# A change to a kernel

A Trainium2 kernel in Tile for eight cores. Each change is traced through the code before it is run; then its result is given, and at the end why.

## The inputs

From the reference program:

~~~python
kernel_name = 'mk_xattn_ffn_d1_seqx_r4_301bf4'
~~~

The reference program's inputs, by name, type and shape, before any split over the cores:

~~~text
x: bfloat16 [4, 512, 512]
ctx_1024: bfloat16 [4, 512, 256]
L0_xattn_Wq: bfloat16 [128, 256]
L0_xattn_bq: bfloat16 [128]
L0_xattn_Wk: bfloat16 [128, 256]
L0_xattn_bk: bfloat16 [128]
L0_ffn_gate_w: bfloat16 [512, 1536]
L0_ffn_up_w: bfloat16 [512, 1536]
L0_ffn_down_w: bfloat16 [1536, 512]
L0_ffn_gate_scale: bfloat16 [1536]
L0_ffn_up_scale: bfloat16 [1536]
L0_ffn_down_scale: bfloat16 [512]
~~~

## The kernel

This version passes the check below.

~~~python
from concourse import mybir
from concourse.libnrt import (
    TRN2_NUM_CORES_PER_NODE,
    PhysicalAddress,
    get_dma_mask_from_physical,
    logical_to_physical_core_id,
)
from concourse.masks import make_identity
BF = mybir.dt.bfloat16
F32 = mybir.dt.float32
U16 = mybir.dt.uint16
ALU = mybir.AluOpType
ACTF = mybir.ActivationFunctionType
AX = mybir.AxisListType
ET = mybir.EngineType
GROUPS = [list(range(8))]
NODE = TRN2_NUM_CORES_PER_NODE
PIECES = [(0, 0, 256), (0, 256, 256), (1, 0, 256), (1, 256, 128), (1, 384, 128)]
def route_to_rank0(arm):
    rank = arm.logical % 8
    phys0 = logical_to_physical_core_id(arm.logical - rank, arm.node_id_4, trn_type="TRN2")
    return rank, PhysicalAddress.from_phys(phys0), get_dma_mask_from_physical(arm.pa.phys, phys0)
def input_shard_spec():
    ab = ("core_a", "core_b")
    return {
        "x": (ab, "hbm", None),
        "ctx_1024": (ab, None, None),
        "L0_ffn_gate_w": (ab, "hbm"),
        "L0_ffn_up_w": (ab, "hbm"),
        "L0_ffn_down_w": (ab, "hbm"),
    }
def kernel(tc, ins, outs):
    nc = tc.nc
    out = outs[0]
    x_d, ctx_d = ins["x"], ins["ctx_1024"]
    gw_d, uw_d, dw_d = ins["L0_ffn_gate_w"], ins["L0_ffn_up_w"], ins["L0_ffn_down_w"]
    v, a, g, pe = nc.vector, nc.scalar, nc.gpsimd, nc.tensor
    with tc.sbuf_pool(name="sb", bufs=1) as sb, tc.psum_pool(name="ps", bufs=1) as ps, tc.manual_schedule(
        engines={ET.PE, ET.DVE, ET.Activation, ET.Pool, ET.SP}
    ):
        def S(shape, dt, name):
            return sb.tile(shape, dt, name=name)
        def P(shape, dt, tag, bufs):
            return ps.tile(shape, dt, tag=tag, bufs=bufs, name="ps_" + tag)
        ctx_sb = S([128, 4, 256], BF, "ctx_sb")
        wqk_sb = S([128, 2, 256], BF, "wqk_sb")
        bqk = S([1, 2, 128], BF, "bqk")
        ones = S([1, 1], BF, "ones")
        rows = S([24, 128], BF, "rows")
        x_sb = S([128, 2, 512], BF, "x_sb")
        gw = S([128, 768], BF, "gw")
        uw = S([128, 768], BF, "uw")
        dw = S([128, 3, 256], BF, "dw")
        dsc = S([128, 512], BF, "dsc")
        ident = S([128, 128], BF, "ident")
        mhalf = S([128, 1], F32, "mhalf")
        warm = S([128, 512], BF, "warm")
        order = [(0, 0), (1, 0), (0, 1), (1, 1), (0, 2), (1, 2), (2, 0), (2, 1), (2, 2)]
        mine = [[S([128, 256], BF, f"m{w}{c}") for c in range(3)] for w in range(3)]
        allw = [[S([128, 8, 256], BF, f"aw{w}{c}") for c in range(3)] for w in range(3)]
        oall = [S([128, 7, n], BF, f"oa{q}") for q, (_, _, n) in enumerate(PIECES)]
        ob = [S([128, n], BF, f"ob{q}") for q, (_, _, n) in enumerate(PIECES)]
        cc_cm = tc.collective(
            replica_groups=GROUPS,
            sems=9 + len(PIECES),
            shared_outs=[allw[w][c][:] for w, c in order] + [o[:] for o in oall],
        )
        cc = cc_cm.__enter__()
        inc = [0]
        def send(i, dst, src):
            inc[0] = cc.remote_dma_broadcast_einops(dst[:], src[:], remote_sem=cc.sems[i], repeat="R p f -> S p R f")
        def send_w(i):
            w, c = order[i]
            send(i, allw[w][c], mine[w][c])
        ctx_v = ctx_d[0].rearrange("(k p) c -> p k c", p=128)
        rowv = lambda name: ins[name].rearrange("(o d) -> o d", o=1)
        nc.sync.dma_start(out=ctx_sb[:, 0:2, :], in_=ctx_v[:, 0:2, :])
        nc.sync.dma_start(out=wqk_sb[:, 1, :], in_=ins["L0_xattn_Wk"][:, :])
        nc.sync.dma_start(out=ctx_sb[:, 2:4, :], in_=ctx_v[:, 2:4, :])
        nc.sync.dma_start(out=wqk_sb[:, 0, :], in_=ins["L0_xattn_Wq"][:, :])
        for j in range(2):
            nc.sync.dma_start(out=x_sb[:, j, :], in_=x_d[0, j * 128:(j + 1) * 128, :])
        nc.sync.dma_start(out=gw[:, 0:256], in_=gw_d[:, 0:256])
        nc.sync.dma_start(out=uw[:, 0:256], in_=uw_d[:, 0:256])
        nc.sync.dma_start(out=gw[:, 256:768], in_=gw_d[:, 256:768])
        nc.sync.dma_start(out=uw[:, 256:768], in_=uw_d[:, 256:768])
        nc.sync.dma_start(out=dw[:], in_=dw_d.rearrange("(k p) c -> p k c", p=128))
        v.memset(warm[:], 0.0)
        v.memset(ones[:], 1.0)
        g.dma_start(out=bqk[:, 1, :], in_=rowv("L0_xattn_bk"))
        make_identity(nc, ident[:])
        g.memset(mhalf[:], -0.5)
        g.dma_start(out=rows[0:12, :], in_=ins["L0_ffn_gate_scale"].rearrange("(o d) -> o d", d=128))
        g.dma_start(out=rows[12:24, :], in_=ins["L0_ffn_up_scale"].rearrange("(o d) -> o d", d=128))
        g.dma_start(
            out=dsc[:], in_=ins["L0_ffn_down_scale"].rearrange("(o d) -> o d", o=1).broadcast_to([128, 512])
        )
        edum = S([1, 1], F32, "edum")
        a.activation(out=edum[:], in_=warm[0:1, 0:1], func=ACTF.Exp)
        a.dma_start(out=bqk[:, 0, :], in_=rowv("L0_xattn_bq"))
        def warmup(n, cols=128, tag="x", bufs=4):
            wps = P([128, 512], F32, tag, bufs)
            for _ in range(n):
                pe.matmul(wps[:, 0:cols], lhsT=warm[:, 0:128], rhs=warm[:, 0:cols], start=True, stop=True)
        warmup(4, 512, "t", 2)
        ex = [S([128, 768], BF, f"ex{w}") for w in range(3)]
        wfull = (gw[:], uw[:], dw[:].rearrange("p k c -> p (k c)"))
        def quant_exp(w, c0, c1):
            cs = slice(c0 * 256, c1 * 256)
            v.tensor_scalar(out=ex[w][:, cs].bitcast(U16), in0=wfull[w][:, cs].bitcast(U16), scalar1=0x7F80, scalar2=None, op0=ALU.bitwise_and)
            v.tensor_scalar(out=ex[w][:, cs], in0=ex[w][:, cs], scalar1=2.0 ** -6, scalar2=24.0, op0=ALU.max, op1=ALU.mult)
        def quant_round(eng, w, c):
            t = sb.tile([128, 256], BF, tag="qt", bufs=3, name="qt")
            e = ex[w][:, c * 256:(c + 1) * 256]
            eng.tensor_tensor(out=t[:], in0=wfull[w][:, c * 256:(c + 1) * 256], in1=e, op=ALU.add)
            eng.tensor_tensor(out=mine[w][c][:], in0=t[:], in1=e, op=ALU.subtract)
        def stats_rstd(mv, name):
            rstd = S([128, 1], F32, name)
            v.tensor_scalar(out=mv[:, 1:2], in0=mv[:, 1:2], scalar1=1e-5, scalar2=None, op0=ALU.add)
            g.tensor_tensor(out=rstd[:], in0=mv[:, 1:2], in1=mhalf[:], op=ALU.pow)
            return rstd
        st1 = S([128, 2, 6], F32, "st1")
        mv1 = [S([128, 2], F32, f"mv1{j}") for j in range(2)]
        rst1 = []
        xn = S([128, 2, 512], BF, "xn")
        def ln1_stats(j):
            v.bn_stats(out=st1[:, j, :], in_=x_sb[:, j, :])
        def ln1_aggr(j):
            v.bn_aggr(out=mv1[j][:], in_=st1[:, j, :])
            rst1.append(stats_rstd(mv1[j], f"rstd1{j}"))
        ctxT = S([128, 2, 512], BF, "ctxT")
        wT = S([128, 2, 2, 128], BF, "wT")
        qkT = S([128, 2, 512], BF, "qkT")
        bqf = S([128, 2], F32, "bqf")
        copy = lambda eng: v.tensor_copy if eng == 0 else a.copy
        def ctx_T(h, eng):
            p = P([128, 2, 256], BF, "t", 2)
            for nk in range(2):
                for ck in range(2):
                    pe.transpose(p[:, ck, nk * 128:(nk + 1) * 128], ctx_sb[:, 2 * h + nk, ck * 128:(ck + 1) * 128], ident[:])
            copy(eng)(out=ctxT[:, :, h * 256:(h + 1) * 256], in_=p[:])
        def w_T(w, eng):
            p = P([128, 2, 128], BF, "a", 2)
            for ck in range(2):
                pe.transpose(p[:, ck, :], wqk_sb[:, w, ck * 128:(ck + 1) * 128], ident[:])
            copy(eng)(out=wT[:, w, :, :], in_=p[:])
        def proj(w, h):
            p = P([128, 256], F32, "x", 4)
            for ck in range(2):
                pe.matmul(p[:], lhsT=wT[:, w, ck, :], rhs=ctxT[:, ck, h * 256:(h + 1) * 256], start=ck == 0, stop=ck == 1)
            return p
        def proj_ev(p, w, h, eng):
            o = qkT[:, w, h * 256:(h + 1) * 256]
            if eng == 0:
                v.tensor_scalar(out=o, in0=p[:], scalar1=bqf[:, w:w + 1], scalar2=None, op0=ALU.add)
            else:
                a.activation(out=o, in_=p[:], func=ACTF.Identity, bias=bqf[:, w:w + 1])
        ctx_T(0, 0)
        w_T(1, 1)
        ctx_T(1, 0)
        w_T(0, 1)
        warmup(1, 256)
        bps = P([128, 2], F32, "t", 2)
        for w in (1, 0):
            pe.matmul(bps[:, w:w + 1], lhsT=bqk[:, w, :], rhs=ones[:], start=True, stop=True)
        v.tensor_copy(out=bqf[:], in_=bps[:])
        ln1_stats(0)
        ln1_stats(1)
        k0 = proj(1, 0)
        k1 = proj(1, 1)
        q0 = proj(0, 0)
        q1 = proj(0, 1)
        proj_ev(k0, 1, 0, 1)
        proj_ev(k1, 1, 1, 0)
        proj_ev(q0, 0, 0, 1)
        proj_ev(q1, 0, 1, 0)
        attnT = S([128, 4, 512], BF, "attnT")
        xnT = S([128, 4, 256], BF, "xnT")
        eng_e = {}
        e_s = {}
        def energy(mt):
            p = P([128, 512], F32, *(("a", 2) if mt < 2 else ("x", 4)))
            pe.matmul(p[:], lhsT=qkT[:, 0, mt * 128:(mt + 1) * 128], rhs=qkT[:, 1, :], start=True, stop=True)
            eng_e[mt] = p
        def rowmax(mt):
            nmax = S([128, 1], F32, f"nmax{mt}")
            v.tensor_reduce(out=nmax[:], in_=eng_e[mt][:], axis=AX.X, op=ALU.max, negate=True)
            e = S([128, 512], BF, f"e{mt}")
            ssum = S([128, 1], F32, f"ssum{mt}")
            a.activation(out=e[:], in_=eng_e[mt][:], func=ACTF.Exp, bias=nmax[:], accum_out=ssum[:])
            e_s[mt] = (e, ssum)
        rs_s = [S([128, 1], F32, f"rs{mt}") for mt in range(4)]
        def recip(mt):
            v.reciprocal(out=rs_s[mt][:], in_=e_s[mt][1][:])
        def norm(mt):
            e, ssum = e_s[mt]
            en = S([128, 512], BF, f"en{mt}")
            v.tensor_scalar(out=en[:], in0=e[:], scalar1=rs_s[mt][:], scalar2=None, op0=ALU.mult)
            p = P([128, 4, 128], BF, "a" if mt == 2 else "t", 2)
            for nk in range(4):
                pe.transpose(p[:, nk, :], en[:, nk * 128:(nk + 1) * 128], ident[:])
            return p
        def evac(mt, p, eng):
            copy(eng)(out=attnT[:, :, mt * 128:(mt + 1) * 128], in_=p[:])
        x2p = [[None, None], [None, None]]
        def residual(j, hh):
            x2p[j][hh] = P([128, 256], F32, "x", 4)
            pe.matmul(x2p[j][hh][:], lhsT=ident[:], rhs=x_sb[:, j, hh * 256:(hh + 1) * 256], start=True, stop=False)
        def xm(j, mt):
            for nk in range(4):
                pe.matmul(
                    x2p[j][mt // 2][:, (mt % 2) * 128:(mt % 2 + 1) * 128], lhsT=xnT[:, nk, j * 128:(j + 1) * 128],
                    rhs=attnT[:, nk, mt * 128:(mt + 1) * 128], start=False, stop=(mt % 2 == 1 and nk == 3),
                )
        xn = S([128, 2, 512], BF, "xn")
        def ln1_norm(j):
            v.tensor_scalar(out=xn[:, j, :], in0=x_sb[:, j, :], scalar1=mv1[j][:, 0:1], scalar2=rst1[j][:], op0=ALU.subtract, op1=ALU.mult)
        def xn_T(j):
            p = P([128, 4, 128], BF, "a", 2)
            for nk in range(4):
                pe.transpose(p[:, nk, :], xn[:, j, nk * 128:(nk + 1) * 128], ident[:])
            a.copy(out=xnT[:, :, j * 128:(j + 1) * 128], in_=p[:])
        st2 = S([128, 2, 2, 6], F32, "st2")
        mv2 = [S([128, 2], F32, f"mv2{j}") for j in range(2)]
        rst2 = [None, None]
        xc = S([128, 2, 512], BF, "xc")
        hs = [slice(0, 256), slice(256, 512)]
        dgl = [S([128, 128], BF, f"dgl{j}") for j in range(2)]
        xlT = S([128, 2, 4, 128], BF, "xlT")
        def ln2_stats(j, hh):
            v.bn_stats(out=st2[:, j, hh, :], in_=x2p[j][hh][:])
        def ln2_rstd(j):
            v.bn_aggr(out=mv2[j][:], in_=st2[:, j, :, :])
            rst2[j] = stats_rstd(mv2[j], f"rstd2{j}")
        def ln2_center(j, hh):
            a.activation(out=xc[:, j, hs[hh]], in_=x2p[j][hh][:], func=ACTF.Identity, bias=mv2[j][:, 0:1], scale=-1.0)
        def ln2_diag(j):
            v.tensor_scalar(out=dgl[j][:], in0=ident[:], scalar1=rst2[j][:], scalar2=-1.0, op0=ALU.mult, op1=ALU.mult)
        def ln2_T(j, eng0=0):
            for k2 in range(2):
                p = P([128, 2, 128], F32, ("t", "a")[k2], 2)
                for hk in range(2):
                    pe.matmul(p[:, hk, :], lhsT=xc[:, j, (2 * k2 + hk) * 128:(2 * k2 + hk + 1) * 128], rhs=dgl[j][:], start=True, stop=True)
                copy(k2 or eng0)(out=xlT[:, j, 2 * k2:2 * k2 + 2, :], in_=p[:])
        for mt in range(4):
            energy(mt)
        kp = P([128, 256], F32, "x", 4)
        def keep(n):
            for _ in range(n):
                pe.matmul(kp[:], lhsT=warm[:, 0:128], rhs=warm[:, 0:256], start=True, stop=True)
        keep(22)
        ln1_aggr(0)
        quant_exp(0, 0, 1)
        rowmax(0)
        rowmax(1)
        rowmax(2)
        recip(0)
        rowmax(3)
        quant_round(g, 0, 0)
        send_w(0)
        pt0 = norm(0)
        evac(0, pt0, 1)
        recip(1)
        ln1_norm(0)
        xn_T(0)
        pt1 = norm(1)
        evac(1, pt1, 1)
        recip(2)
        quant_exp(1, 0, 1)
        quant_round(g, 1, 0)
        send_w(1)
        pt2 = norm(2)
        recip(3)
        residual(0, 0)
        residual(0, 1)
        evac(2, pt2, 0)
        pt3 = norm(3)
        sdum = S([128, 1], F32, "sdum")
        a.activation(out=sdum[:], in_=mhalf[:], func=ACTF.Silu)
        xm(0, 0)
        xm(0, 1)
        ln1_aggr(1)
        evac(3, pt3, 0)
        xm(0, 2)
        xm(0, 3)
        quant_exp(0, 1, 2)
        ln2_stats(0, 0)
        quant_exp(1, 1, 2)
        ln2_stats(0, 1)
        ln2_rstd(0)
        ln2_center(0, 0)
        ln2_center(0, 1)
        sc = S([128, 24], F32, "sc")
        p = P([128, 24], BF, "t", 2)
        pe.transpose(p[:], rows[:], ident[:24, :24])
        keep(5)
        quant_round(v, 0, 1)
        send_w(2)
        v.tensor_copy(out=sc[:], in_=p[:])
        ln2_diag(0)
        ln2_T(0)
        quant_round(g, 1, 1)
        send_w(3)
        residual(1, 0)
        residual(1, 1)
        x2 = S([128, 2, 512], F32, "x2")
        fT = S([128, 2, 12, 128], BF, "fT")
        its = [it for c in range(3) for it in (2 * c, 2 * c + 1, 6 + 2 * c, 7 + 2 * c)]
        waited = set()
        def need(w, c):
            i = order.index((w, c))
            if i not in waited:
                waited.add(i)
                cc.wait_inc(cc.sems[i], inc[0], acquire=[allw[w][c][:]])
        def gate_up(j, it):
            half, c, o = it // 6, (it % 6) // 2, (it % 2) * 128
            need(0, c)
            need(1, c)
            pg = P([128, 128], F32, "a", 2)
            pu = P([128, 128], F32, "t", 2)
            for w, pp in ((0, pg), (1, pu)):
                for hk in range(4):
                    pe.matmul(pp[:], lhsT=allw[w][c][:, hk * 2 + half, o:o + 128], rhs=xlT[:, j, hk, :], start=hk == 0, stop=hk == 3)
            s = sb.tile([128, 128], BF, tag="s", bufs=3, name="s")
            a.activation(out=s[:], in_=pg[:], func=ACTF.Silu, scale=sc[:, it:it + 1])
            v.scalar_tensor_tensor(out=fT[:, j, it, :], in0=pu[:], scalar=sc[:, 12 + it:13 + it], in1=s[:], op0=ALU.mult, op1=ALU.mult)
        def keep_x2(j, hh):
            a.copy(out=x2[:, j, hs[hh]], in_=x2p[j][hh][:])
        def down(j, cols, tags):
            ps_ = [P([128, n], F32, tg, 4 if tg == "x" else 2) for (_, n), tg in zip(cols, tags)]
            for c in range(3):
                need(2, c)
                for (c0, n), p_ in zip(cols, ps_):
                    h, o = c0 // 256, c0 % 256
                    for gq in range(4):
                        pe.matmul(
                            p_[:], lhsT=fT[:, j, 3 * gq + c, :], rhs=allw[2][c][:, 2 * gq + h, o:o + n],
                            start=c == 0 and gq == 0, stop=c == 2 and gq == 3,
                        )
            return ps_
        def finish(q, p_):
            j, c0, n = PIECES[q]
            cs = slice(c0, c0 + n)
            t = sb.tile([128, n], F32, tag="ot", bufs=2, name="ot")
            v.tensor_tensor(out=t[:], in0=p_[:], in1=dsc[:, cs], op=ALU.mult)
            v.tensor_tensor(out=ob[q][:], in0=t[:], in1=x2[:, j, cs], op=ALU.add)
        def xm_second():
            for mt in range(4):
                xm(1, mt)
        side = {
            0: lambda: (quant_exp(0, 2, 3), quant_round(g, 0, 2), send_w(4), ln1_norm(1), xn_T(1)),
            1: lambda: (quant_exp(1, 2, 3),),
            2: lambda: (quant_round(v, 1, 2), send_w(5), xm_second()),
            3: lambda: (keep_x2(0, 0),),
            4: lambda: (ln2_stats(1, 0), ln2_stats(1, 1)),
            5: lambda: (ln2_rstd(1), ln2_center(1, 0), quant_exp(2, 0, 3)),
            6: lambda: (ln2_center(1, 1), quant_round(g, 2, 0), send_w(6)),
            7: lambda: (ln2_diag(1), quant_round(g, 2, 1), send_w(7)),
            8: lambda: (ln2_T(1, 1), quant_round(g, 2, 2), send_w(8)),
            9: lambda: keep_x2(0, 1),
            10: lambda: keep_x2(1, 0),
            11: lambda: keep_x2(1, 1),
        }
        for n, it in enumerate(its):
            gate_up(0, it)
            if n in side:
                side[n]()
        for it in its[:4]:
            gate_up(1, it)
        d0 = down(0, [(0, 256), (256, 256)], "xx")
        finish(0, d0[0])
        finish(1, d0[1])
        for it in its[4:]:
            gate_up(1, it)
        for q in range(2, len(PIECES)):
            (d,) = down(1, [PIECES[q][1:]], "x")
            finish(q, d)
        od = out.rearrange("b (s j p) c -> j p (b s) c", s=2, j=2)
        for arm in tc.SwitchCoreId([ET.Pool, ET.SP], n=512):
            rank, to, mask = route_to_rank0(arm)
            if rank:
                for q in range(len(PIECES)):
                    cc.remote_dma(
                        oall[q][:, rank - 1, :], ob[q][:], remote_sem=cc.sems[9 + q],
                        pid=to.pnc, routing_id=to.rid, dma_engine_mask=mask,
                    )
                continue
            arrivals = 0
            for r in range(1, 8):
                src = logical_to_physical_core_id(arm.logical + r, arm.node_id_4, trn_type="TRN2")
                arrivals += bin(get_dma_mask_from_physical(src, arm.pa.phys)).count("1")
            for q, (j, c0, n) in enumerate(PIECES):
                cc.wait_inc(cc.sems[9 + q], arrivals, acquire=[oall[q][:]])
                nc.sync.dma_start(out=od[j, :, 0, c0:c0 + n], in_=ob[q][:])
                nc.sync.dma_start(out=od[j, :, 1:8, c0:c0 + n], in_=oall[q][:])
        cc_cm.__exit__(None, None, None)
~~~

## The check

Each version is built for the chip and then run in the instruction-level simulator with its race detector on. The run must end, and the outputs must be finite and agree with the reference within bounds. A version can fail by a data race, a semaphore race, a deadlock, NaN or inf, wrong values, a read of memory that it has not written, or a refusal by the build. The simulator fills memory that was never written with NaN and refuses most reads of bytes that still belong to an earlier tile. Tile gives a tile its slot at its first write; tiles of one tag take their slots in the order in which the code first writes them, while other ready work may be reordered; a deadlock over slots is found when the kernel is built.

## Change 1, to the kernel above

~~~diff
--- before.py
+++ after.py
@@ -78,6 +78,7 @@
         nc.sync.dma_start(out=wqk_sb[:, 1, :], in_=ins["L0_xattn_Wk"][:, :])
         nc.sync.dma_start(out=ctx_sb[:, 2:4, :], in_=ctx_v[:, 2:4, :])
         nc.sync.dma_start(out=wqk_sb[:, 0, :], in_=ins["L0_xattn_Wq"][:, :])
+        nc.sync.dma_start(out=bqk[:, 0, :], in_=rowv("L0_xattn_bq"))
         for j in range(2):
             nc.sync.dma_start(out=x_sb[:, j, :], in_=x_d[0, j * 128:(j + 1) * 128, :])
         nc.sync.dma_start(out=gw[:, 0:256], in_=gw_d[:, 0:256])
@@ -87,8 +88,8 @@
         nc.sync.dma_start(out=dw[:], in_=dw_d.rearrange("(k p) c -> p k c", p=128))
         v.memset(warm[:], 0.0)
         v.memset(ones[:], 1.0)
+        make_identity(nc, ident[:])
         g.dma_start(out=bqk[:, 1, :], in_=rowv("L0_xattn_bk"))
-        make_identity(nc, ident[:])
         g.memset(mhalf[:], -0.5)
         g.dma_start(out=rows[0:12, :], in_=ins["L0_ffn_gate_scale"].rearrange("(o d) -> o d", d=128))
         g.dma_start(out=rows[12:24, :], in_=ins["L0_ffn_up_scale"].rearrange("(o d) -> o d", d=128))
@@ -97,7 +98,6 @@
         )
         edum = S([1, 1], F32, "edum")
         a.activation(out=edum[:], in_=warm[0:1, 0:1], func=ACTF.Exp)
-        a.dma_start(out=bqk[:, 0, :], in_=rowv("L0_xattn_bq"))
         def warmup(n, cols=128, tag="x", bufs=4):
             wps = P([128, 512], F32, tag, bufs)
             for _ in range(n):
@@ -125,9 +125,11 @@
         xn = S([128, 2, 512], BF, "xn")
         def ln1_stats(j):
             v.bn_stats(out=st1[:, j, :], in_=x_sb[:, j, :])
-        def ln1_aggr(j):
-            v.bn_aggr(out=mv1[j][:], in_=st1[:, j, :])
-            rst1.append(stats_rstd(mv1[j], f"rstd1{j}"))
+        def ln1_aggr():
+            for j in range(2):
+                v.bn_aggr(out=mv1[j][:], in_=st1[:, j, :])
+            for j in range(2):
+                rst1.append(stats_rstd(mv1[j], f"rstd1{j}"))
         ctxT = S([128, 2, 512], BF, "ctxT")
         wT = S([128, 2, 2, 128], BF, "wT")
         qkT = S([128, 2, 512], BF, "qkT")
@@ -249,15 +251,18 @@
             for _ in range(n):
                 pe.matmul(kp[:], lhsT=warm[:, 0:128], rhs=warm[:, 0:256], start=True, stop=True)
         keep(22)
-        ln1_aggr(0)
+        ln1_aggr()
         quant_exp(0, 0, 1)
         rowmax(0)
+        quant_exp(1, 0, 1)
         rowmax(1)
         rowmax(2)
+        quant_round(g, 0, 0)
+        send_w(0)
+        quant_round(g, 1, 0)
+        send_w(1)
         recip(0)
         rowmax(3)
-        quant_round(g, 0, 0)
-        send_w(0)
         pt0 = norm(0)
         evac(0, pt0, 1)
         recip(1)
@@ -266,26 +271,27 @@
         pt1 = norm(1)
         evac(1, pt1, 1)
         recip(2)
-        quant_exp(1, 0, 1)
-        quant_round(g, 1, 0)
-        send_w(1)
+        quant_exp(0, 1, 2)
+        quant_round(g, 0, 1)
+        send_w(2)
         pt2 = norm(2)
         recip(3)
         residual(0, 0)
         residual(0, 1)
+        keep(2)
+        pt3 = norm(3)
         evac(2, pt2, 0)
-        pt3 = norm(3)
         sdum = S([128, 1], F32, "sdum")
         a.activation(out=sdum[:], in_=mhalf[:], func=ACTF.Silu)
         xm(0, 0)
         xm(0, 1)
-        ln1_aggr(1)
+        quant_exp(1, 1, 2)
         evac(3, pt3, 0)
         xm(0, 2)
         xm(0, 3)
-        quant_exp(0, 1, 2)
+        quant_round(g, 1, 1)
+        send_w(3)
         ln2_stats(0, 0)
-        quant_exp(1, 1, 2)
         ln2_stats(0, 1)
         ln2_rstd(0)
         ln2_center(0, 0)
@@ -293,16 +299,18 @@
         sc = S([128, 24], F32, "sc")
         p = P([128, 24], BF, "t", 2)
         pe.transpose(p[:], rows[:], ident[:24, :24])
-        keep(5)
-        quant_round(v, 0, 1)
-        send_w(2)
-        v.tensor_copy(out=sc[:], in_=p[:])
+        residual(1, 0)
+        residual(1, 1)
+        ln1_norm(1)
+        xn_T(1)
+        quant_exp(0, 2, 3)
         ln2_diag(0)
         ln2_T(0)
-        quant_round(g, 1, 1)
-        send_w(3)
-        residual(1, 0)
-        residual(1, 1)
+        v.tensor_copy(out=sc[:], in_=p[:])
+        quant_round(g, 0, 2)
+        send_w(4)
+        xm(1, 0)
+        xm(1, 1)
         x2 = S([128, 2, 512], F32, "x2")
         fT = S([128, 2, 12, 128], BF, "fT")
         its = [it for c in range(3) for it in (2 * c, 2 * c + 1, 6 + 2 * c, 7 + 2 * c)]
@@ -344,19 +352,16 @@
             t = sb.tile([128, n], F32, tag="ot", bufs=2, name="ot")
             v.tensor_tensor(out=t[:], in0=p_[:], in1=dsc[:, cs], op=ALU.mult)
             v.tensor_tensor(out=ob[q][:], in0=t[:], in1=x2[:, j, cs], op=ALU.add)
-        def xm_second():
-            for mt in range(4):
-                xm(1, mt)
         side = {
-            0: lambda: (quant_exp(0, 2, 3), quant_round(g, 0, 2), send_w(4), ln1_norm(1), xn_T(1)),
-            1: lambda: (quant_exp(1, 2, 3),),
-            2: lambda: (quant_round(v, 1, 2), send_w(5), xm_second()),
-            3: lambda: (keep_x2(0, 0),),
-            4: lambda: (ln2_stats(1, 0), ln2_stats(1, 1)),
-            5: lambda: (ln2_rstd(1), ln2_center(1, 0), quant_exp(2, 0, 3)),
-            6: lambda: (ln2_center(1, 1), quant_round(g, 2, 0), send_w(6)),
-            7: lambda: (ln2_diag(1), quant_round(g, 2, 1), send_w(7)),
-            8: lambda: (ln2_T(1, 1), quant_round(g, 2, 2), send_w(8)),
+            0: lambda: (xm(1, 2), xm(1, 3), quant_exp(1, 2, 3), quant_round(g, 1, 2), send_w(5)),
+            1: lambda: ln2_stats(1, 0),
+            2: lambda: ln2_stats(1, 1),
+            3: lambda: (ln2_rstd(1), ln2_center(1, 0)),
+            4: lambda: (ln2_center(1, 1), quant_exp(2, 0, 1), quant_round(g, 2, 0), send_w(6)),
+            5: lambda: (quant_exp(2, 1, 2), quant_round(g, 2, 1), send_w(7)),
+            6: lambda: (ln2_diag(1), keep_x2(0, 0)),
+            7: lambda: (quant_exp(2, 2, 3), quant_round(g, 2, 2), send_w(8)),
+            8: lambda: ln2_T(1, 1),
             9: lambda: keep_x2(0, 1),
             10: lambda: keep_x2(1, 0),
             11: lambda: keep_x2(1, 1),
@@ -365,15 +370,14 @@
             gate_up(0, it)
             if n in side:
                 side[n]()
-        for it in its[:4]:
+        for it in its[:8]:
             gate_up(1, it)
-        d0 = down(0, [(0, 256), (256, 256)], "xx")
-        finish(0, d0[0])
-        finish(1, d0[1])
-        for it in its[4:]:
+        (d,) = down(0, [PIECES[0][1:]], "x")
+        finish(0, d)
+        for it in its[8:]:
             gate_up(1, it)
-        for q in range(2, len(PIECES)):
-            (d,) = down(1, [PIECES[q][1:]], "x")
+        for q in range(1, len(PIECES)):
+            (d,) = down(PIECES[q][0], [PIECES[q][1:]], "x")
             finish(q, d)
         od = out.rearrange("b (s j p) c -> j p (b s) c", s=2, j=2)
         for arm in tc.SwitchCoreId([ET.Pool, ET.SP], n=512):
~~~

### Trace

1. Hunks in diff order.
 - The load of `bqk[:, 0, :]` moves from the `a` queue to the sync queue.
 - `make_identity` moves ahead of the `bqk[:, 1, :]` load on the Pool queue.
 - `ln1_aggr()` now does both halves, with two `bn_aggr` then two `stats_rstd`; it touches `mv1`, `rst1` and `st1`.
 - The attention section reorders `quant_exp`, `quant_round` and `send_w(0..3)`. It also adds `keep(2)` on `kp` and puts `norm(3)` before `evac(2, pt2, 0)`.
 - The LN2 section drops `keep(5)` and moves `residual(1, *)`, `ln1_norm(1)`, `xn_T(1)`, `send_w(4)`, `xm(1, 0)` and `xm(1, 1)` ahead of the gate loop. The copy of `sc` now follows `ln2_T(0)`.
 - `xm_second` goes, and `side` is redistributed.
 - The tail runs `down` one piece at a time, with `its[:8]` and `its[8:]` around the first.

2. The bias row. `bqk` is `[1, 2, 128]`, and its halves are written by two disjoint loads, `nc.sync.dma_start(out=bqk[:, 0, :]...)` and `g.dma_start(out=bqk[:, 1, :]...)`. The reader is `pe.matmul(bps[:, w:w + 1], lhsT=bqk[:, w, :]...)`, coded after both. Both operands are plain copies with no cast, so the sync queue can carry the moved load. `ident` is still written before the first `pe.transpose`. Nothing is lost.

3. `ln1_aggr()`. Both `ln1_stats` calls come earlier, so `st1[:, 0]` and `st1[:, 1]` are written. The second loop appends j=0 then j=1, so `rst1[0]` and `rst1[1]` exist before `ln1_norm(0)` and `ln1_norm(1)`. Is `mv1[j][:, 0:1]` damaged by the in-place epsilon add? It writes only `mv1[j][:, 1:2]`, so the mean stays. No call with an argument, `ln1_aggr(1)`, remains.

4. Each quantised block needs its exponents first.
 - Block (0,0): `quant_exp(0, 0, 1)` precedes `quant_round(g, 0, 0)`.
 - Block (1,0): `quant_exp(1, 0, 1)`, after `rowmax(0)`, precedes its round.
 - Block (0,1): `quant_exp(0, 1, 2)` comes directly before.
 - Block (1,1): `quant_exp(1, 1, 2)` comes before `evac(3, pt3, 0)`, and its round after `xm(0, 3)`.
 - Block (0,2): `quant_exp(0, 2, 3)` comes before `ln2_diag(0)`, and its round after the `sc` copy.
 - Block (1,2): both are in side 0.
 - Blocks (2,0), (2,1) and (2,2): sides 4, 5 and 7 each hold their own `quant_exp(2, c, c+1)`.

 All nine blocks are covered once. The two blocks that `v` rounded now run on `g` with the same add and subtract on SBUF bf16, which GpSimd may touch. The `qt` tag still has 3 slots, and each `t` is last read by the following subtract, so every reuse waits on earlier code.

5. Sends against waits. `order` gives (0,0)=0, (1,0)=1, (0,1)=2, (1,1)=3, (0,2)=4, (1,2)=5, (2,c)=6..8. Each `send_w(i)` follows the round that fills its `mine`. Trip n=0 of the gate loop calls `need(0,0)` and `need(1,0)`, and sends 0 to 4 are already coded. Trip n=4 (it=2, c=1) needs 2 and 3, also sent. Trip n=8 (it=4, c=2) needs 4 and 5; send 5 is in side 0. `down` needs 6, 7 and 8, sent in sides 4, 5 and 7.

 Could a core wait for a peer's send that itself sits behind a wait on this core? Every wait on index i has send i earlier in the same program on all eight cores. Send 5 sits only behind waits 0 and 1, and sends 6 to 8 behind at most waits 0 to 3 (side 7 runs before n=8's `need`). No cycle forms. Each semaphore serves one send index and `waited` holds each to one wait, so no foreign increment can meet a wait.

6. Tag "x", 4 slots, first writes in order: the `warmup` tile s0, k0 s1, k1 s2, q0 s3, q1 s0, energy 2 s1, energy 3 s2, `kp` s3, x2p00 s0, x2p01 s1, x2p10 s2, x2p11 s3. x2p11 takes the bank of `kp`. Is `kp` still used afterwards? Its last use is `keep(2)`, before `norm(3)`; the old `keep(5)` is removed, and `residual(1, 1)` comes later. x2p10 needs energy 3 released, and `rowmax(3)` is earlier. The next "x" tile is the one of `down(0, ...)`; it needs x2p00, whose last reader is `keep_x2(0, 0)` in side 6. The q=1 to 4 tiles need x2p01 (side 9), x2p10 (side 10), x2p11 (side 11), then the q=0 tile, read by `finish(0, d)`. All are coded earlier.

7. Tag "t", 2 slots: pt0, pt1, pt3, the scale transpose `p`, the first tile of `ln2_T(0)`, then `pu`. Does delaying `v.tensor_copy(out=sc[:], in_=p[:])` past `ln2_T(0)` block? `p` takes the slot of pt1, freed by `evac(1, pt1, 1)`. The `ln2_T(0)` tile takes the slot of pt3, freed by `evac(3, pt3, 0)`. The second `pu` needs `p` freed, and the `sc` copy precedes the gate loop. Inside `ln2_T` and `xn_T`, `p` is a local name, so the copy reads the transpose. It closes with one slot to spare.

8. Tag "a", 2 slots: energy 0, energy 1, `xn_T(0)`, pt2, `xn_T(1)`, the second tile of `ln2_T(0)`, `pg`. `xn_T(1)` needs the `xn_T(0)` copy, which is done. The `ln2_T(0)` tile needs pt2, freed by `evac(2, pt2, 0)`. That evacuation now follows `norm(3)`: the scaling of `en3` on `v` needs only `e3` and `rs_s[3]`, and its transposes write a "t" tile, so PE and `v` do not wait on each other in a ring. In side 8, `ln2_T(1, 1)` takes "t" and "a" behind gate tiles whose readers, Silu and `scalar_tensor_tensor`, are already coded.

9. Accumulation in `x2p[1]`. `residual(1, hh)` opens each with `start=True`; `xm` adds with `start=False`. The PSUM page of the Trainium skill says the first-matmul flag clears the bits of the whole 2 KiB bank on the quadrants written. Does another `start=True` fall in the same bank while the group is open? Gate groups use "a" and "t", `kp` is dead, and every "x" tile has its own bank. `xm(1, 0)` and `xm(1, 1)` fill x2p10, and side 0's `xm(1, 2)` and `xm(1, 3)` fill x2p11. Their operands are `xnT[:, :, 128:256]` from `xn_T(1)` and `attnT` from the four `evac` calls, all earlier. `ln2_stats(1, *)` follow in sides 1 and 2.

10. LN2 of the second half: stats in sides 1 and 2, `ln2_rstd(1)` and centre 0 in side 3, centre 1 in side 4, `ln2_diag(1)` in side 6, `ln2_T(1, 1)` in side 8. Each reader follows its writer, and `gate_up(1, ...)` begins after all sides.

11. The tail. `PIECES[0][1:]` is (0, 256), `down(0, [(0, 256)], "x")` returns one tile, and the unpacking fits. Pieces 1 to 4 pass `PIECES[q][0]` as 0, 1, 1, 1, and the last three run after `its[8:]` complete `fT[:, 1]`. `need(2, c)` waits in the first call only, and later calls read the same `allw`. `finish(1, d)` reads `x2[:, 0, 256:512]`, written by side 9. Each `ob[q]` is still written once before the output section. It is sound.

12. No new operand kind and no new storage appear. The riskiest reuse is `residual(1, 1)` taking the bank of `kp`; it closes because `keep(2)` is the last use of that tile. The delayed `sc` copy comes next, and it closes ahead of the first `pu`. No fault was found on any path, so the forecast is a pass.

Verdict before the run: it passes the check (chance of passing: 90 in 100).

### Result

The version passed the check.

## Why change 1 passed

A near version deadlocked:

~~~text
concourse.bass_interp.DeadlockException: Deadlock detected!
Tile ps_x_408 (needed by I-409, InstMatmult from kernel.py::210) is waiting for a slot of tag 'x' of pool 'ps' (bufs=4); all of that tag's slots are held by ps_x_253, ps_x_356, ps_x_358, ps_x_406.
If the tiles on a line above must be live at the same time, raise bufs= for their tag or give some of them another tag.
Core 0, ins I-412, InstMatmult from kernel.py::223 deadlocked waiting for instruction I-409, InstMatmult from kernel.py::210 to start in instruction I-412
Core 0, ins I-413, InstMatmult from kernel.py::223 deadlocked waiting for instruction I-412, InstMatmult from kernel.py::223 to start in instruction I-413
[cut]
~~~

From that version to this one:

~~~diff
--- before.py
+++ after.py
@@ -305,5 +305,4 @@
         xn_T(1)
         quant_exp(0, 2, 3)
-        keep(2)
         ln2_diag(0)
         ln2_T(0)
~~~

The tightest place is tag "x", which has four slots. First writes run: `warmup`, k0, k1, q0, q1, energy 2, energy 3, `kp`, then x2p00, x2p01, x2p10, x2p11. The twelfth tile, written by `residual(1, 1)`, needs the slot that `kp` holds. It is free because the last use of `kp` in this version is the `keep(2)` coded before `pt3 = norm(3)`.

The near version had one more line, `keep(2)` after `quant_exp(0, 2, 3)`, behind both `residual(1, ...)` calls. Its message fits: the tile `ps_x_408` waits for a slot while `ps_x_253`, `ps_x_356`, `ps_x_358` and `ps_x_406` hold all four. Likely `ps_x_253` is `kp` and the other three are x2p00, x2p01 and x2p10. `kp` could be freed only after the later `keep(2)` on PE, which stood behind the blocked matmul I-409; I-412 and I-413 wait in that same line. Removing the late `keep(2)` ends the use of `kp` before the fourth residual tile.

The deciding rule comes from the message and from how Tile hands out slots: a tile keeps its slot until its last access. The passing kernel before the change used `keep(5)` before `residual(1, 0)`, which kept it safe.

On a chip. No chip run of this version is shown, and a pass in the simulator leaves that open.

The trace in hindsight. The forecast was right. Step 6 decided it: it listed the "x" tiles in order and closed the reuse of the bank of `kp` by its last `keep(2)`, the very place where the near version stopped. The result settles the doubts over tags "t" and "a" and the send order in this build and simulation. Step 5 is right but loose in "sends 6 to 8 behind at most waits 0 to 3 (side 7 runs before n=8's `need`)": send 8 is in side 7 and that bound holds, but `need` runs through `cc.wait_inc`, which only declares a count; later reads of `allw` wait, so sends 6 to 8 are held only indirectly: their `quant_exp` stands on `v` behind the `scalar_tensor_tensor` of gate trips whose matmuls read `allw`. Its finding of no cycle stands. Step 7 is false in "It closes with one slot to spare": tag "t" has two slots, and during `ln2_T(0)` the scale transpose `p` and the first `ln2_T(0)` tile hold both, so it closes with none to spare. Step 1 is wrong on one move: `residual(1, *)` already stood ahead of the gate loop and only moved ahead of `ln2_diag(0)`.

To carry over. When a change moves first writes of a PSUM tag ahead of other work, list that tag's tiles in write order and check that the tile whose slot each takes has its last use, filler matmuls included, earlier in the code.
